# A change to a kernel

A Trainium2 kernel in Tile. Each change is traced through the code before it is run; then its result is given, and at the end why.

## The inputs

From the reference program:

~~~python
kernel_name = 'mk_adj_preln_d2_adj_512_aa432c'
def setup_inputs(seed: int = 0):
    np.random.seed(seed)
    _w = jnp.asarray
    def _rec_inputs():
        import jax
        import jax.numpy as jnp
        _gk = jax.random.key(seed)
        x = -0.0003929 + 0.9999 * jax.random.normal(jax.random.fold_in(_gk, 1), (32, 512, 512), jnp.float32)
        _w = (1.0 + jnp.arange(512, dtype=jnp.float32)) ** -0.5
        _w = _w / _w.mean()
        _pij = jnp.clip(0.03125 * _w[:, None] * _w[None, :], 0.0, 1.0)
        _a = jax.random.uniform(jax.random.fold_in(_gk, 2), (32, 512, 512)) < _pij
        _a = jnp.logical_or(_a, jnp.eye(512, dtype=bool))
        _af = _a.astype(jnp.float32)
        _af = _af * jax.random.uniform(jax.random.fold_in(_gk, 3), (32, 512, 512), jnp.float32, 0.05, 1)
        adj = _af
        _nm = jnp.ones((32, 512), dtype=bool)
        nodemask = jnp.where(_nm, 1.0, 0.0).astype(jnp.float32)
        return x, adj, nodemask
    x, adj, nodemask = _rec_inputs()
    def _L0_gnn_setup():
        import jax, jax.numpy as jnp
        import numpy as np
        EPS = 1e-06
        key = jax.random.key(seed)
        k1, k2, k3 = jax.random.split(key, 3)
        B, N, F, O = (8, 4096, 512, 512)
        x = jax.random.normal(k1, (B, N, F), dtype=jnp.float32)
        adj = jax.random.uniform(k2, (B, N, N), dtype=jnp.float32)
        W = jax.random.normal(k3, (O, 2 * F), dtype=jnp.float32) * (1.0 / np.sqrt(2 * F))
        return {'x': x, 'adj': adj, 'W': W}
    _L0_gnn_all = _L0_gnn_setup()
    _L0_gnn_in = {k: v for k, v in _L0_gnn_all.items() if k in ('W', )}
    del _L0_gnn_all
    def _L1_gnn_setup():
        import jax, jax.numpy as jnp
        import numpy as np
        B, N, IN_DIM, ATT_DIM = (2, 8192, 512, 512)
        key = jax.random.key(seed)
        k1, k2, k3, k4 = jax.random.split(key, 4)
        X = jax.random.normal(k1, (B, N, IN_DIM), dtype=jnp.float32)
        adj = jax.random.uniform(k2, (B, N, N), dtype=jnp.float32)
        mask = jnp.ones((B, N), dtype=jnp.float32)
        Wqk = jax.random.normal(k3, (IN_DIM, 2 * ATT_DIM), dtype=jnp.float32) / np.sqrt(IN_DIM)
        Wv = jax.random.normal(k4, (IN_DIM, IN_DIM), dtype=jnp.float32) / np.sqrt(IN_DIM)
        return {'X': X, 'adj': adj, 'mask': mask, 'Wqk': Wqk, 'Wv': Wv}
    _L1_gnn_all = _L1_gnn_setup()
    _L1_gnn_in = {k: v for k, v in _L1_gnn_all.items() if k in ('Wqk', 'Wv', )}
    del _L1_gnn_all
    return {
        "x": x,
        "adj": adj,
        "nodemask": nodemask,
        "L0_gnn_W": _L0_gnn_in["W"],
        "L1_gnn_Wqk": _L1_gnn_in["Wqk"],
        "L1_gnn_Wv": _L1_gnn_in["Wv"],
    }
~~~

## The kernel

This version passes the check below.

~~~python
import math
from contextlib import ExitStack
import concourse.bass as bass
import concourse.tile as tile
from concourse import mybir
from concourse.bass import ts
from concourse.masks import make_identity
from concourse._compat import with_exitstack
from concourse.bass_isa import ReduceOp
F32 = mybir.dt.float32
AF = mybir.ActivationFunctionType
ALU = mybir.AluOpType
AX = mybir.AxisListType
P = 128
DEG_EPS = 1e-6
LN_EPS = 1e-5
@with_exitstack
def kernel_body(
    ctx: ExitStack,
    tc: tile.TileContext,
    x: bass.AP,
    adj: bass.AP,
    nodemask: bass.AP,
    w0: bass.AP,
    wqk: bass.AP,
    wv: bass.AP,
    out: bass.AP,
):
    nc = tc.nc
    B, N, F = x.shape
    C = N // P
    H = F // 2
    Q = 4
    R = 32
    assert N == F == 512 and w0.shape[0] == F and wv.shape[1] == F
    scale = 1.0 / math.sqrt(wqk.shape[1] // 2)
    const = ctx.enter_context(tc.tile_pool(name="const", bufs=1))
    big = ctx.enter_context(tc.tile_pool(name="big", bufs=1))
    small = ctx.enter_context(tc.tile_pool(name="small", bufs=2))
    dram = ctx.enter_context(tc.tile_pool(name="dram", bufs=2, space=bass.MemoryType.DRAM))
    ps_m = ctx.enter_context(tc.tile_pool(name="ps_m", bufs=8, space=bass.MemoryType.PSUM))
    LEFT = {1: 0, 2: 1, 3: 2, 4: 3, 5: 4, 6: 5, 7: 6}
    RIGHT = {1: 0, 2: 2, 3: 3, 4: 1, 5: 4, 6: 5, 7: 6}
    def slots(tag, bufs, name, pool=None):
        return (pool or big).tile([P, 7, 2, H], F32, tag=tag, bufs=bufs, name=name)
    def block(name):
        return big.tile([P, 2, H], F32, tag="tmp", bufs=5, name=name)
    def mm_tile(name):
        return ps_m.tile([P, 2, H], F32, tag="m", name=name)
    def add(o, a, b):
        nc.vector.tensor_tensor(o, a, b, op=ALU.add)
    def sub(o, a, b):
        nc.vector.tensor_tensor(o, a, b, op=ALU.subtract)
    def copy(o, i):
        nc.scalar.activation(o, i, AF.Copy)
    def left_sums(t):
        def s(i):
            return t[:, i, :, :]
        return [
            lambda: add(s(4), s(2), s(3)), lambda: sub(s(6), s(0), s(2)),
            lambda: sub(s(5), s(4), s(0)), lambda: sub(s(2), s(1), s(5)),
        ]
    def right_sums(t):
        def s(i):
            return t[:, i, :, :]
        return [
            lambda: sub(s(4), s(1), s(0)), lambda: sub(s(6), s(3), s(1)),
            lambda: sub(s(5), s(3), s(4)), lambda: sub(s(1), s(2), s(5)),
        ]
    def both(f, g):
        return lambda: (f(), g())
    def product(name, terms, place, finish):
        def m(k, p, first):
            n = 0
            for lt, rt in terms:
                for rc in range(2):
                    for dk in range(2):
                        nc.tensor.matmul(
                            p[:, rc, :],
                            lt[:, LEFT[k], dk, ts(rc, P)],
                            rt[:, RIGHT[k], dk, :],
                            start=first and n == 0,
                            stop=True,
                            skip_group_check=True,
                        )
                        n += 1
                yield
        pp = mm_tile(f"pp_{name}")
        yield from m(1, pp, True)
        c11 = place(0, 0)
        copy(c11, pp)
        pr = mm_tile(f"pr_{name}")
        yield from m(2, pr, True)
        finish(0, 0, c11, pr, c11)
        yield from m(6, pp, False)
        c12 = place(0, 1)
        copy(c12, pp)
        pq = mm_tile(f"pq_{name}")
        yield from m(5, pq, True)
        m5 = block(f"m5_{name}")
        copy(m5, pq)
        yield from m(7, pp, False)
        c22 = place(1, 1)
        copy(c22, pp)
        finish(1, 1, c22, m5, c22)
        yield from m(3, pq, False)
        finish(0, 1, c12, pq, c12)
        yield from m(4, pp, False)
        finish(1, 0, None, pp, None)
    def run(order, products, plan):
        for n, k in enumerate(order):
            p = products[k]
            if p is not None:
                next(p)
            for f in plan.get(n, []):
                f()
            if p is not None and k not in order[n + 1:]:
                assert next(p, "end") == "end"
    PAIR = [0, 0, 1, 0, 1, 0, 1, 0, 1, 0, 1, 0, 1, 1]
    SINGLE = [0] * 14
    def by_rows(src):
        t = src.rearrange("(q c r) f -> q r c f", q=Q, c=C)
        return [t[q] for q in range(Q)]
    def load_rows(t, src):
        for q, rows in enumerate(by_rows(src)):
            nc.sync.dma_start(out=t[q * R:(q + 1) * R, :, :], in_=rows)
    def half_rows(src, h, name):
        t = big.tile([P, 2, 512], F32, tag="n", bufs=3, name=name)
        for q, rows in enumerate(by_rows(src)):
            nc.sync.dma_start(out=t[q * R:(q + 1) * R, :, :], in_=rows[:, 2 * h:2 * h + 2, :])
        return t
    def exchange(src, name, t=None, queue=None):
        if t is None:
            t = big.tile([P, 8, P], F32, tag="s", bufs=2, name=name)
        for q in range(Q):
            (queue or nc.sync).dma_start(out=t[q * R:(q + 1) * R, :, :], in_=src[:, :, ts(q, P)].rearrange("k r j -> r k j"))
        return t
    def turn(t, h, dst):
        o = dst[:, 2 * h:2 * h + 2, :, :].rearrange("p a b (k r) -> p k (a b) r", r=R)
        nc.vector.transpose(o, t.rearrange("p k (c r) -> p k c r", r=R))
    mhalf = const.tile([P, C], F32, name="mhalf")
    nc.vector.memset(mhalf, -0.5)
    identity = const.tile([P, P], F32, name="identity")
    make_identity(nc, identity)
    X, HT, AT, DEG, Y, H1M, H1T, U, V, W = ({} for _ in range(10))
    def load_x(b):
        X[b] = big.tile([P, C, 512], F32, tag="x", bufs=2, name=f"x_{b}")
        load_rows(X[b], x[b])
    def norm_tiles(name):
        mv = small.tile([P, C, 2], F32, tag=f"mv{name[0]}", name=f"mv{name}")
        rstd = small.tile([P, C], F32, tag=f"rstd{name[0]}", name=f"rstd{name}")
        nmr = small.tile([P, C], F32, tag=f"nmr{name[0]}", name=f"nmr{name}")
        return mv, rstd, nmr
    def statistics(src, t, c, name):
        st = small.tile([P, 6], F32, tag="st", bufs=4, name=f"st{name}_{c}")
        nc.vector.bn_stats(st, src)
        nc.vector.bn_aggr(t[0][:, c, :], st)
    def variance(t):
        mv, rstd, nmr = t
        nc.vector.tensor_scalar(rstd, mv[:, :, 1], LN_EPS, None, op0=ALU.add)
        nc.gpsimd.tensor_tensor(rstd, rstd, mhalf, op=ALU.pow)
    def shift(t):
        mv, rstd, nmr = t
        nc.vector.scalar_tensor_tensor(nmr, mv[:, :, 0], -1.0, rstd, op0=ALU.mult, op1=ALU.mult)
    def normalize(o, i, t, c):
        nc.scalar.activation(o, i, AF.Relu, scale=t[1][:, c:c + 1], bias=t[2][:, c:c + 1])
    def scratch(tag, name):
        return dram.tile([C, P, 512], F32, tag=tag, name=name)
    def halves(d):
        return d.rearrange("(h c) (q r) j -> h (c q) r j", h=2, q=Q)
    class Turned:
        def __init__(self, tag, b, bufs, held):
            self.d = scratch(f"d{tag}", f"d{tag}_{b}")
            self.tag, self.b, self.bufs, self.held = tag, b, bufs, held
            self.s = {}
        def read(self, h):
            self.s[h] = exchange(halves(self.d)[h], f"s{self.tag}_{self.b}_{h}")
        def turn(self, h):
            if h == 0:
                self.held[self.b] = slots(self.tag, self.bufs, f"{self.tag}_{self.b}")
            turn(self.s.pop(h), h, self.held[self.b])
        def sums(self, i):
            left_sums(self.held[self.b])[i]()
    class FrontH:
        def __init__(self, b):
            self.b = b
            self.to = Turned("hT", b, 1, HT)
            self.t = norm_tiles(f"0_{b}")
            self.n = {}
        def load(self, h):
            self.n[h] = half_rows(x[self.b], h, f"n_{self.b}_{h}")
        def stats(self, c):
            statistics(self.n[c // 2][:, c % 2, :], self.t, c, f"0_{self.b}")
        def write(self, c):
            v = self.n[c // 2][:, c % 2, :]
            normalize(v, v, self.t, c)
            nc.sync.dma_start(out=self.to.d[c], in_=v)
    class FrontA:
        def __init__(self, b):
            self.b = b
            self.to = Turned("aT", b, 2, AT)
            DEG[b] = small.tile([P, C], F32, tag="deg", bufs=4, name=f"deg_{b}")
            self.rdeg = small.tile([P, C], F32, tag="rdeg", name=f"rdeg_{b}")
            self.n = {}
        def load(self, h):
            self.n[h] = half_rows(adj[self.b], h, f"a_{self.b}_{h}")
        def sum(self, c):
            v = self.n[c // 2][:, c % 2, :]
            nc.scalar.activation(v, v, AF.Copy, accum_out=DEG[self.b][:, c:c + 1])
        def degrees(self, h):
            v = DEG[self.b][:, 2 * h:2 * h + 2]
            nc.vector.tensor_scalar(v, v, DEG_EPS, None, op0=ALU.max)
            nc.vector.reciprocal(self.rdeg[:, 2 * h:2 * h + 2], v)
        def write(self, c):
            v = self.n[c // 2][:, c % 2, :]
            nc.scalar.activation(v, v, AF.Copy, scale=self.rdeg[:, c:c + 1])
            nc.sync.dma_start(out=self.to.d[c], in_=v)
    class FrontH1:
        def __init__(self, b):
            self.b = b
            self.to = Turned("h1T", b, 1, H1T)
            self.t = norm_tiles(f"1_{b}")
        def stats(self, c):
            statistics(X[self.b][:, c, :], self.t, c, f"1_{self.b}")
        def rows(self, c):
            return H1M[self.b][:, 2 * (c // 2):2 * (c // 2) + 2, c % 2, :]
        def write(self, c):
            if c == 0:
                H1M[self.b] = slots("h1m", 1, f"h1m_{self.b}")
            normalize(self.rows(c), X[self.b][:, c, :].rearrange("p (a f) -> p a f", a=2), self.t, c)
            nc.sync.dma_start(out=self.to.d[c].rearrange("p (a f) -> p a f", a=2), in_=self.rows(c))
        def mask(self, c):
            nc.scalar.activation(self.rows(c), self.rows(c), AF.Copy, scale=mraw[:, c, self.b:self.b + 1])
        def sums(self, i):
            right_sums(H1M[self.b])[i]()
    def into(t):
        def finish(r, c, o, p, s):
            if s is None:
                copy(t[:, 2 * r + c, :, :], p)
            else:
                add(o, p, s)
        return (lambda r, c: t[:, 2 * r + c, :, :]), finish
    def layer0_y(b):
        y = Y[b] = slots("y", 1, f"y_{b}")
        place, finish = into(y)
        def end(r, c, o, p, s):
            finish(r, c, o, p, s)
            t = right_sums(y)
            if (r, c) == (0, 1):
                for f in t[:3]:
                    f()
            elif (r, c) == (1, 0):
                t[3]()
        return product(f"y_{b}", [(HT[b], w2R)], place, end)
    def layer0_out(b):
        def place(r, c):
            return block(f"o_{b}_{r}{c}")
        def finish(r, c, o, p, s):
            dst = X[b][:, 2 * r:2 * r + 2, ts(c, H)]
            if s is not None:
                add(o, p, s)
                p = o
            nc.vector.scalar_tensor_tensor(dst, p, 0.0, dst, op0=ALU.max, op1=ALU.add)
        return product(f"o_{b}", [(HT[b], w1R), (AT[b], Y[b])], place, finish)
    def layer1_u(b):
        u = U[b] = big.tile([P, 4, 2, H], F32, tag="u", bufs=1, name=f"u_{b}")
        return product(f"u_{b}", [(AT[b], H1M[b])], *into(u))
    def layer1_t(b):
        acc = W[b] = small.tile([P, 2, C], F32, tag="acc", name=f"acc_{b}")
        def place(r, c):
            return block(f"t_{b}_{r}{c}")
        def finish(r, c, o, p, s):
            if s is None:
                o = place(r, c)
            else:
                add(o, p, s)
                p = o
            for rc in range(2):
                nc.vector.scalar_tensor_tensor(
                    o[:, rc, :], p[:, rc, :], 1.0, U[b][:, 2 * r + c, rc, :],
                    op0=ALU.mult, op1=ALU.mult,
                    accum_out=acc[:, c, 2 * r + rc:2 * r + rc + 1],
                )
        return product(f"t_{b}", [(H1T[b], mR)], place, finish)
    def layer1_v(b):
        v = V[b] = big.tile([P, 4, 2, H], F32, tag="v", bufs=1, name=f"v_{b}")
        return product(f"v_{b}", [(H1T[b], vR)], *into(v))
    class Softmax:
        def __init__(self, b):
            self.b = b
            self.w = small.tile([P, C], F32, tag="w", name=f"w_{b}")
            self.e = small.tile([P, C], F32, tag="e", name=f"e_{b}")
            self.sm = small.tile([P, C], F32, tag="sm", name=f"sm_{b}")
            for n in ("top", "gtop", "ntop", "es", "gs", "rs"):
                setattr(self, n, small.tile([P, 1], F32, tag=n, name=f"{n}_{b}"))
        def scores(self):
            acc, w = W.pop(self.b), self.w
            add(w, acc[:, 0, :], acc[:, 1, :])
            nc.vector.tensor_tensor(w, w, DEG[self.b], op=ALU.mult)
            nc.vector.tensor_tensor(w, w, mcol[:, :, self.b], op=ALU.mult)
            nc.vector.tensor_reduce(self.top, w, AX.X, ALU.max)
        def maximum(self):
            nc.gpsimd.partition_all_reduce(self.gtop, self.top, channels=P, reduce_op=ReduceOp.max)
        def exponents(self):
            nc.vector.tensor_scalar(self.ntop, self.gtop, -1.0, None, op0=ALU.mult)
            nc.scalar.activation(self.e, self.w, AF.Exp, bias=self.ntop)
        def row_sum(self):
            nc.vector.tensor_reduce(self.es, self.e, AX.X, ALU.add)
            nc.gpsimd.partition_all_reduce(self.gs, self.es, channels=P, reduce_op=ReduceOp.add)
        def weights(self):
            nc.vector.reciprocal(self.rs, self.gs)
            nc.vector.tensor_scalar(self.sm, self.e, self.rs, None, op0=ALU.mult)
        def apply(self, c):
            o = X[self.b][:, c, :].rearrange("p (a f) -> p a f", a=2)
            nc.vector.scalar_tensor_tensor(
                o, V[self.b][:, 2 * (c // 2):2 * (c // 2) + 2, c % 2, :], self.sm[:, c:c + 1], o,
                op0=ALU.mult, op1=ALU.add,
            )
        def store(self, h):
            for q, dst in enumerate(by_rows(out[self.b])):
                nc.sync.dma_start(
                    out=dst[:, 2 * h:2 * h + 2, :], in_=X[self.b][q * R:(q + 1) * R, 2 * h:2 * h + 2, :]
                )
    w1R, w2R, mR, vR = (slots(n, 1, n, const) for n in ("w1R", "w2R", "mR", "vR"))
    def weight_source(src):
        return src.rearrange("(k r) j -> k r j", r=R)
    def turn_right(t, h, k, dst):
        nc.vector.transpose(
            dst[:, 2 * k + h, :, :].rearrange("p b (k r) -> p k b r", r=R),
            t[:, :, ts(k, 2 * R)].rearrange("p k (c r) -> p k c r", r=R),
        )
    def turn_rows(t, h, dst, ordered):
        t = t.rearrange("p k (a r) -> p k a r", r=R)
        if ordered:
            for q in range(2):
                o = dst.rearrange("p a (c q r) -> p q c a r", c=C, q=Q)[:, 2 * h + q]
                nc.vector.transpose(o, t[:, q * 4:(q + 1) * 4, :, :])
        else:
            nc.vector.transpose(dst[:, :, ts(h, H)].rearrange("p a (k r) -> p k a r", r=R), t)
    mcol = const.tile([P, C, B], F32, name="mcol")
    mraw = const.tile([P, C, B], F32, name="mraw")
    def whole(tag, name):
        return big.tile([P, C, 512], F32, tag=tag, bufs=1, name=name)
    def slot_rows(tag, name):
        t = slots(tag, 1, name)[:, 0:4, :, :].rearrange("p s b f -> p (s b f)")
        return t.rearrange("p (c f) -> p c f", c=C)
    def in_order(t):
        return t.rearrange("p (c q r) -> p q c r", c=C, q=Q)
    def natural(t):
        return t.rearrange("p (q c r) -> p q c r", c=C, q=Q)
    held = {}
    def turn_chunk(src, c, name):
        p = held[name, c] = mm_tile(f"{name}_{c}").rearrange("p a f -> p (a f)")
        for k in range(C):
            nc.tensor.transpose(p[:, ts(k, P)], src[:, ts(k, P)], identity)
    def keep_chunk(dst, c, name):
        copy(
            dst[:, 2 * (c // 2):2 * (c // 2) + 2, :, ts(c % 2, P)],
            held.pop((name, c)).rearrange("p (a b i) -> p a b i", a=2, b=2),
        )
    FH, FA, F1 = {}, {}, {}
    engines = {mybir.EngineType.PE, mybir.EngineType.Activation, mybir.EngineType.DVE, mybir.EngineType.SP}
    def start():
        load_x(0)
        s2 = [exchange(weight_source(w0[:, F:2 * F])[8 * h:8 * h + 8], f"sw2_{h}", queue=nc.scalar) for h in range(2)]
        fa = FA[0] = FrontA(0)
        fa.load(0)
        fa.load(1)
        s1 = exchange(weight_source(w0[:, 0:F]), "sw1", whole("v", "sw1").rearrange("p c (k f) -> p (c k) f", f=P))
        fh = FH[1] = FrontH(1)
        fh.load(0)
        sq = exchange(weight_source(wqk[:, 0:F]), "swq", whole("u", "swq").rearrange("p c (k f) -> p (c k) f", f=P))
        sk = exchange(
            weight_source(wqk[:, F:2 * F]), "swk", slot_rows("h1m", "swk").rearrange("p c (k f) -> p (c k) f", f=P)
        )
        t = norm_tiles("0_0")
        for c in range(C):
            statistics(X[0][:, c, :], t, c, "0_0")
        variance(t)
        shift(t)
        h0 = HT[0] = slots("hT", 1, "hT_0")
        for h in range(2):
            for k in range(2):
                turn_right(s2[h], h, k, w2R)
        for c in range(C):
            v = block(f"h_{c}").rearrange("p a f -> p (a f)")
            nc.scalar.activation(
                in_order(v), natural(X[0][:, c, :]), AF.Relu, scale=t[1][:, c:c + 1], bias=t[2][:, c:c + 1]
            )
            turn_chunk(v, c, "h")
            if c > 0:
                keep_chunk(h0, c - 1, "h")
        keep_chunk(h0, 3, "h")
        for f in right_sums(w2R)[:3] + left_sums(h0)[:3] + right_sums(w2R)[3:] + left_sums(h0)[3:]:
            f()
        a0 = AT[0] = slots("aT", 2, "aT_0")
        rows = {}
        def scale_a(c):
            rows[c] = block(f"a_{c}").rearrange("p a f -> p (a f)")
            nc.scalar.activation(
                in_order(rows[c]), natural(fa.n[c // 2][:, c % 2, :]), AF.Copy, scale=fa.rdeg[:, c:c + 1]
            )
        fa.sum(0)
        fa.sum(1)
        plan = {
            0: [lambda: fa.sum(2), lambda: fa.degrees(0)],
            1: [lambda: turn_right(s1[:, 0:8], 0, 0, w1R), lambda: turn_right(s1[:, 0:8], 0, 1, w1R), lambda: fa.sum(3)],
            2: [lambda: turn_right(s1[:, 8:16], 1, 0, w1R), lambda: turn_right(s1[:, 8:16], 1, 1, w1R),
                lambda: fa.degrees(1), lambda: scale_a(0)],
            3: [right_sums(w1R)[0], right_sums(w1R)[1], lambda: scale_a(1)],
            4: [right_sums(w1R)[2], right_sums(w1R)[3], lambda: scale_a(2), lambda: turn_chunk(rows[0], 0, "a")],
            5: [lambda: keep_chunk(a0, 0, "a"), lambda: turn_chunk(rows[1], 1, "a"), lambda: scale_a(3)],
            6: [lambda: keep_chunk(a0, 1, "a"), lambda: turn_chunk(rows[2], 2, "a")],
        }
        run(SINGLE[:7], [layer0_y(0)], plan)
        fh.load(1)
        fb = FA[1] = FrontA(1)
        fb.load(0)
        mt = block("mask")
        mask_sb = mt[:B, :, :].rearrange("b a f -> b (a f)")
        nc.sync.dma_start(out=mask_sb, in_=nodemask)
        wqT = slot_rows("h1T", "wqT")
        later = {}
        def at(n, f, *args):
            later.setdefault(n, []).append(lambda: f(*args))
        at(0, keep_chunk, a0, 2, "a")
        at(0, turn_chunk, rows[3], 3, "a")
        at(1, keep_chunk, a0, 3, "a")
        for k in range(4):
            at(2 + k // 2, left_sums(a0)[k])
        for c in range(C):
            at(4 + c, fh.stats, c)
            at(9 + c, fh.write, c)
        at(7, variance, fh.t)
        later.setdefault(8, []).append(lambda: shift(fh.t))
        at(5, fb.sum, 0)
        at(6, fb.sum, 1)
        at(6, fb.degrees, 0)
        at(7, fb.write, 0)
        at(8, fb.write, 1)
        def late_weights():
            held["wkT"] = whole("v", "wkT")
        def wv_rows():
            held["wv"] = whole("u", "wv")
            load_rows(held["wv"], wv)
        def wv_right(c):
            copy(
                vR[:, 2 * (c // 2):2 * (c // 2) + 2, c % 2, :], held["wv"][:, c, :].rearrange("p (a f) -> p a f", a=2)
            )
        at(8, turn_rows, sq[:, 0:8], 0, wqT, True)
        at(9, turn_rows, sq[:, 8:16], 1, wqT, True)
        at(9, wv_rows)
        at(10, late_weights)
        at(10, lambda: turn_rows(sk[:, 0:8], 0, held["wkT"], False))
        at(11, lambda: turn_rows(sk[:, 8:16], 1, held["wkT"], False))
        def mask_order():
            held["mk"] = block("mask_by")[:B, :, :].rearrange("b a f -> b (a f)")
            nc.vector.tensor_copy(
                in_order(held["mk"]), natural(mask_sb)
            )
        def mask_turn():
            p = held["pmk"] = mm_tile("pmk").rearrange("p a f -> p (a f)")[:, 0:C * B].rearrange("p (c b) -> p c b", c=C)
            for c in range(C):
                nc.tensor.transpose(p[:, c, :], held["mk"][:, ts(c, P)], identity[:B, :B])
        def mask_keep():
            nc.scalar.activation(mcol, held["pmk"], AF.Copy, scale=scale)
            nc.scalar.activation(mraw, held["pmk"], AF.Copy)
        at(2, mask_order)
        at(3, mask_turn)
        at(4, mask_keep)
        at(13, fh.to.read, 0)
        for c in range(2):
            at(12 + c, wv_right, c)
        run(SINGLE, [layer0_out(0)], later)
        plan = {}
        def at2(n, f, *args):
            plan.setdefault(n, []).append(lambda: f(*args))
        def multiply(d):
            p = held["m", d] = mm_tile(f"pm_{d}")
            for a in range(C):
                nc.tensor.matmul(
                    p.rearrange("p a f -> p (a f)"), wqT[:, a, ts(d, P)], held["wkT"][:, a, :],
                    start=(a == 0), stop=(a == C - 1),
                )
        def keep(d):
            copy(mR[:, 2 * (d // 2):2 * (d // 2) + 2, d % 2, :], held["m", d])
        for d in range(C):
            at2(3 * d, multiply, d)
        at2(0, fh.to.read, 1)
        f = F1[0] = FrontH1(0)
        for c in range(C):
            at2(c // 2, f.stats, c)
        at2(2, variance, f.t)
        at2(3, shift, f.t)
        for c in range(C):
            at2(3 + c, f.write, c)
            at2(7 + c, f.mask, c)
        for d in range(C):
            at2(3 * d + 3, keep, d)
        at2(4, fh.to.turn, 0)
        at2(5, fh.to.turn, 1)
        for k in range(4):
            at2(6 + k, fh.to.sums, k)
            at2(10 + k, f.sums, k)
        at2(4, fb.load, 1)
        f2 = FH[2] = FrontH(2)
        at2(8, f2.load, 0)
        at2(9, f2.load, 1)
        at2(11, f.to.read, 0)
        at2(12, f.to.read, 1)
        at2(13, wv_right, 2)
        at2(13, wv_right, 3)
        run(SINGLE, [None], plan)
        plan.clear()
        t1 = f.to
        at2(0, fb.sum, 2)
        at2(1, fb.sum, 3)
        at2(2, fb.degrees, 1)
        at2(3, fb.write, 2)
        at2(4, fb.write, 3)
        at2(3, t1.turn, 0)
        at2(4, t1.turn, 1)
        at2(4, fb.to.read, 0)
        at2(6, fb.to.read, 1)
        for c in range(C):
            at2(c, f2.stats, c)
            at2(5 + c, f2.write, c)
        at2(4, variance, f2.t)
        plan[5].insert(0, lambda: shift(f2.t))
        at2(7, fb.to.turn, 0)
        at2(9, fb.to.turn, 1)
        for k in range(4):
            at2(10 + k, fb.to.sums, k)
        fc = FA[2] = FrontA(2)
        at2(5, fc.load, 0)
        at2(8, fc.load, 1)
        at2(9, load_x, 1)
        at2(9, fc.sum, 0)
        at2(10, fc.sum, 1)
        at2(10, fc.degrees, 0)
        at2(11, fc.write, 0)
        at2(12, fc.write, 1)
        f3 = FH[3] = FrontH(3)
        at2(12, f3.load, 0)
        at2(12, fc.to.read, 0)
        at2(13, f3.load, 1)
        run(PAIR, [layer0_y(1), layer1_u(0)], plan)
    with tc.manual_schedule(engines=engines):
        start()
        for i in range(1, B + 1):
            plan = {}
            def at(n, f, *args):
                plan.setdefault(n, []).append(lambda: f(*args))
            if i + 1 < B:
                ta, th = FA[i + 1].to, FH[i + 1].to
                n = 1 if i > 1 else 5
                at(1, ta.turn, 0)
                at(n + 2, ta.turn, 1)
                at(3, th.read, 0)
                at(n + 4, th.read, 1)
                for k in range(4):
                    at(n + 3 + k, ta.sums, k)
            if i == 1:
                for c in (2, 3):
                    at(c - 2, FA[2].sum, c)
                    at(c, FA[2].write, c)
                plan[2].insert(0, lambda: FA[2].degrees(1))
                at(3, ta.read, 1)
                for k in range(4):
                    at(k, right_sums(mR)[k])
                    at(4 + k, right_sums(vR)[k])
                    at(10 + k, F1[0].to.sums, k)
            if i + 2 < B:
                f = FH[i + 2]
                for c in range(C):
                    at(6 + c, f.stats, c)
                at(9, variance, f.t)
                at(10, shift, f.t)
                for c in range(C):
                    at(10 + c, f.write, c)
            if i < B:
                run(SINGLE, [layer0_out(i)], plan)
            plan = {}
            if i < B:
                f = F1[i] = FrontH1(i)
                for c in range(C):
                    at(c // 2, f.stats, c)
                at(2, variance, f.t)
                at(3, shift, f.t)
                for c in range(C):
                    at(3 + c, f.write, c)
                    at(7 + c, f.mask, c)
                at(10, f.sums, 0)
                for k in range(1, 4):
                    at(10 + k, f.sums, k)
            if i + 1 < B:
                at(1, th.turn, 0)
                at(2, th.turn, 1)
                for k in range(4):
                    at(5 + k, th.sums, k)
            if i + 2 < B:
                f = FA[i + 2] = FrontA(i + 2)
                at(0, f.load, 0)
                at(1, f.load, 1)
            if i < B:
                at(10, F1[i].to.read, 0)
                at(12, F1[i].to.read, 1)
            if i == B:
                s = Softmax(B - 1)
                for n, f in ((8, s.scores), (9, s.maximum), (10, s.exponents), (11, s.row_sum), (12, s.weights)):
                    at(n, f)
            run(
                PAIR if i < B else sorted(PAIR), [layer1_t(i - 1), layer1_v(i - 1)], plan,
            )
            if i == B:
                for c in range(C):
                    s.apply(c)
                    if c % 2:
                        s.store(c // 2)
                break
            plan = {}
            s = Softmax(i - 1)
            for n, f in ((0, s.scores), (1, s.maximum), (2, s.exponents), (3, s.row_sum), (4, s.weights)):
                at(n, f)
            for c in range(C):
                at(5 + c, s.apply, c)
            at(6, s.store, 0)
            at(8, s.store, 1)
            t1 = F1[i].to
            at(3, t1.turn, 0)
            at(4, t1.turn, 1)
            for k in range(4):
                at(9 + k, t1.sums, k)
            if i + 2 < B:
                f = FA[i + 2]
                for h in range(2):
                    for c in range(2):
                        at(1 + 5 * h + c, f.sum, 2 * h + c)
                        at(4 + 5 * h + c, f.write, 2 * h + c)
                    at(3 + 5 * h, f.degrees, h)
                at(9, f.to.read, 0)
                at(12, f.to.read, 1)
            if i + 1 < B:
                at(11, load_x, i + 1)
            if i + 3 < B:
                f = FH[i + 3] = FrontH(i + 3)
                at(12, f.load, 0)
                at(13, f.load, 1)
            run(PAIR, [layer0_y(i + 1) if i + 1 < B else None, layer1_u(i)], plan)
_INS = ['x', 'adj', 'nodemask', 'L0_gnn_W', 'L1_gnn_Wqk', 'L1_gnn_Wv']
_OUTS = [((32, 512, 512), 'float32')]
def kernel(**inputs):
    import numpy as _np
    import concourse.bacc as _bacc
    import concourse.tile as _tile
    from concourse import mybir as _mybir
    from concourse.bass_utils import run_bass_kernel_spmd as _run
    nc = _bacc.Bacc("TRN2", target_bir_lowering=False, num_devices=1)
    arrays, args = {}, []
    for name in _INS:
        a = _np.ascontiguousarray(inputs[name])
        arrays[f"in_{name}_dram"] = a
        args.append(nc.dram_tensor(f"in_{name}_dram", a.shape, _mybir.dt.from_np(a.dtype), kind="ExternalInput").ap())
    for i, (shape, dtype) in enumerate(_OUTS):
        dt = _mybir.dt.from_np(_np.dtype(dtype))
        args.append(nc.dram_tensor(f"out_{i}_dram", shape, dt, kind="ExternalOutput").ap())
    with _tile.TileContext(nc) as tc:
        kernel_body(tc, *args)
    r = _run(nc, [arrays], core_ids=[0])
    got = tuple(r.results[0][f"out_{i}_dram"] for i in range(len(_OUTS)))
    return got[0]
~~~

## The check

Each version is built for the chip and then run in the instruction-level simulator with its race detector on. The run must end, and the outputs must be finite and agree with the reference within bounds. A version can fail by a data race, a semaphore race, a deadlock, NaN or inf, wrong values, a read of memory that it has not written, or a refusal by the build. The simulator fills memory that was never written with NaN and refuses most reads of bytes that still belong to an earlier tile. Tile gives a tile its slot at its first write; tiles of one tag take their slots in the order in which the code first writes them, while other ready work may be reordered; a deadlock over slots is found when the kernel is built.

## Change 1, to the kernel above

~~~diff
--- before.py
+++ after.py
@@ -129,11 +129,11 @@
         for q, rows in enumerate(by_rows(src)):
             nc.sync.dma_start(out=t[q * R:(q + 1) * R, :, :], in_=rows[:, 2 * h:2 * h + 2, :])
         return t
-    def exchange(src, name, t=None, queue=None):
+    def exchange(src, name, t=None):
         if t is None:
             t = big.tile([P, 8, P], F32, tag="s", bufs=2, name=name)
         for q in range(Q):
-            (queue or nc.sync).dma_start(out=t[q * R:(q + 1) * R, :, :], in_=src[:, :, ts(q, P)].rearrange("k r j -> r k j"))
+            nc.sync.dma_start(out=t[q * R:(q + 1) * R, :, :], in_=src[:, :, ts(q, P)].rearrange("k r j -> r k j"))
         return t
     def turn(t, h, dst):
         o = dst[:, 2 * h:2 * h + 2, :, :].rearrange("p a b (k r) -> p k (a b) r", r=R)
@@ -362,7 +362,7 @@
     engines = {mybir.EngineType.PE, mybir.EngineType.Activation, mybir.EngineType.DVE, mybir.EngineType.SP}
     def start():
         load_x(0)
-        s2 = [exchange(weight_source(w0[:, F:2 * F])[8 * h:8 * h + 8], f"sw2_{h}", queue=nc.scalar) for h in range(2)]
+        s2 = [exchange(weight_source(w0[:, F:2 * F])[8 * h:8 * h + 8], f"sw2_{h}") for h in range(2)]
         fa = FA[0] = FrontA(0)
         fa.load(0)
         fa.load(1)
@@ -478,10 +478,12 @@
         def multiply(d):
             p = held["m", d] = mm_tile(f"pm_{d}")
             for a in range(C):
-                nc.tensor.matmul(
-                    p.rearrange("p a f -> p (a f)"), wqT[:, a, ts(d, P)], held["wkT"][:, a, :],
-                    start=(a == 0), stop=(a == C - 1),
-                )
+                for e in range(C):
+                    nc.tensor.matmul(
+                        p.rearrange("p a f -> p (a f)")[:, ts(e, P)], wqT[:, a, ts(d, P)],
+                        held["wkT"][:, a, ts(e, P)],
+                        start=(a == 0 and e == 0), stop=True, skip_group_check=True,
+                    )
         def keep(d):
             copy(mR[:, 2 * (d // 2):2 * (d // 2) + 2, d % 2, :], held["m", d])
         for d in range(C):
@@ -535,15 +537,8 @@
         at2(5, fc.load, 0)
         at2(8, fc.load, 1)
         at2(9, load_x, 1)
-        at2(9, fc.sum, 0)
-        at2(10, fc.sum, 1)
-        at2(10, fc.degrees, 0)
-        at2(11, fc.write, 0)
-        at2(12, fc.write, 1)
         f3 = FH[3] = FrontH(3)
         at2(12, f3.load, 0)
-        at2(12, fc.to.read, 0)
-        at2(13, f3.load, 1)
         run(PAIR, [layer0_y(1), layer1_u(0)], plan)
     with tc.manual_schedule(engines=engines):
         start()
@@ -551,25 +546,29 @@
             plan = {}
             def at(n, f, *args):
                 plan.setdefault(n, []).append(lambda: f(*args))
-            if i + 1 < B:
-                ta, th = FA[i + 1].to, FH[i + 1].to
-                n = 1 if i > 1 else 5
-                at(1, ta.turn, 0)
-                at(n + 2, ta.turn, 1)
-                at(3, th.read, 0)
-                at(n + 4, th.read, 1)
-                for k in range(4):
-                    at(n + 3 + k, ta.sums, k)
             if i == 1:
-                for c in (2, 3):
-                    at(c - 2, FA[2].sum, c)
-                    at(c, FA[2].write, c)
-                plan[2].insert(0, lambda: FA[2].degrees(1))
-                at(3, ta.read, 1)
+                f, ta, th = FA[2], FA[2].to, FH[2].to
+                for h in range(2):
+                    for c in range(2):
+                        at(3 * h + c, f.sum, 2 * h + c)
+                        at(3 * h + c + 2, f.write, 2 * h + c)
+                    plan[3 * h + 2].insert(0, lambda h=h: FA[2].degrees(h))
+                    at(5 + 3 * h, ta.read, h)
+                    at(9 + 3 * h, ta.turn, h)
+                    at(10 + 3 * h, th.read, h)
+                at(4, FH[3].load, 1)
                 for k in range(4):
                     at(k, right_sums(mR)[k])
                     at(4 + k, right_sums(vR)[k])
                     at(10 + k, F1[0].to.sums, k)
+            elif i + 1 < B:
+                ta, th = FA[i + 1].to, FH[i + 1].to
+                at(1, ta.turn, 0)
+                at(3, ta.turn, 1)
+                at(3, th.read, 0)
+                at(5, th.read, 1)
+                for k in range(4):
+                    at(4 + k, ta.sums, k)
             if i + 2 < B:
                 f = FH[i + 2]
                 for c in range(C):
@@ -594,8 +593,9 @@
                 for k in range(1, 4):
                     at(10 + k, f.sums, k)
             if i + 1 < B:
-                at(1, th.turn, 0)
-                at(2, th.turn, 1)
+                n = 1 if i > 1 else 3
+                at(n, th.turn, 0)
+                at(n + 1, th.turn, 1)
                 for k in range(4):
                     at(5 + k, th.sums, k)
             if i + 2 < B:
@@ -626,6 +626,9 @@
                 at(5 + c, s.apply, c)
             at(6, s.store, 0)
             at(8, s.store, 1)
+            if i == 1:
+                for k in range(4):
+                    at(5 + k, FA[2].to.sums, k)
             t1 = F1[i].to
             at(3, t1.turn, 0)
             at(4, t1.turn, 1)
~~~

### Trace

1. Hunks.
- a. `exchange` loses `queue`; the `sw2` loads (tag `s`) move from the ACT queue to SP.
- b. `multiply`: four 128-column matmuls per `a` into one PSUM tile of tag `m`, `start` only at a=0, e=0.
- c. Last run of `start` (S3) loses `fc.sum/degrees/write`, `fc.to.read 0` and `f3.load 1` (tags `n`, `s`, `deg`, `rdeg`, `daT`).
- d. First run of i=1 (A1) gains FA[2]'s sums and writes of chunks 0 and 1, `degrees(0)`, `ta.read 0` and `FH[3].load 1`.
- e. Second run of i=1 (B1): `th.turn` moves to steps 3, 4.
- f. Third run of i=1 (C1): `FA[2].to.sums` at steps 5 to 8.

2. Hunk a. SP order: x_0, sw2_0, sw2_1, a_0_0, a_0_1, sw1, n_1_0, swq, swk. Tag `s` takes 2 of 2 slots, tag `n` 3 of 3; none of these DMAs waits for a slot. They are plain fp32 copies without cast or transpose, legal on SP.

3. Hunk b. The tile `[P, 2, H]` fp32 is 2048 bytes per partition, one bank. The Trainium skill, "PSUM — Partial Sum Buffer", states that a first matmul clears the written-bits of the whole bank on the quadrants written, and that later ones overwrite where the bit is clear and add where it is set, provided the column sets are disjoint.
- a=0, e=0: 128 output partitions, all four quadrants cleared, columns 0:128 written.
- a=0, e=1..3: bits clear, overwrite columns 128:512.
- a=1..3: bits set, accumulate.
Operands are `wqT[:, a, ts(d, P)]` [128,128] and `wkT[:, a, ts(e, P)]` [128,128], both SBUF. Each column block receives the sum over four `a`, the same product as before.

4. Hunk d, plan keys. h=0: `sum 0` at 0, `write 0` at 2, `sum 1` at 1, `write 1` at 3; `plan[2]` exists and becomes [degrees(0), write 0]. h=1: `sum 2` at 3, `write 2` at 5, `sum 3` at 4, `write 3` at 6; `plan[5]` held [ta.read 0, write 2] and becomes [degrees(1), ta.read 0, write 2]. Further: `ta.read` at 5 and 8, `ta.turn` at 9 and 12, `th.read` at 10 and 13. `at` binds arguments at the call and `lambda h=h` binds h. All keys are at most 13.

5. Are reads of the `daT` scratch preceded by writes? `halves(d)[0]` is `d[0], d[1]`, written at steps 2, 3, read at 5. Half 1 is `d[2], d[3]`, written at 5, 6, read at 8. `degrees(0)` at 2 follows sums at 0, 1; `degrees(1)` at 5 follows sums at 3, 4. `th.read` takes `dhT_2`, written by `f2.write` in S3 steps 5 to 8. DRAM tag `daT`: daT_2 is first written at A1 step 2, daT_3 in C1 step 4; daT_1 was last read in S3 step 6.

6. Tag `n`, 3 slots.
- S3: n_2_0 is released by `f2.write 1` at step 6, n_2_1 at step 8, a_1_1 at step 4.
- `fc.load 0` at 5 (live: n_2_0, n_2_1, a_2_0). `fc.load 1` at 8 takes n_2_0's slot. `f3.load 0` at 12 takes n_2_1's. Live at the end: a_2_0, a_2_1, n_3_0.
- A1 step 4: `FH[3].load 1` needs a fourth; a_2_0's last access is the DMA of `write 1` at step 3, earlier on the SP queue, depending on ACT `write 1` and DVE `degrees(0)`, both earlier in code.
- `f.stats` of FH[3] at 6..9; chunks 2, 3 read `n[1]`, set at step 4. Writes at 10..13.
- B1: a_3_0 at step 0 and a_3_1 at step 1; a_2_1 was released at A1 step 6, n_3_0 at 11, n_3_1 at 13. Every release precedes its claim in code order.

7. Tag `s`, 2 slots.
- S3: h1T_0 halves turned at 3, 4; saT_1_0 read 4, turned 7; saT_1_1 read 6, turned 9. Empty at the end.
- A1: saT_2_0 at 5, saT_2_1 at 8 (2 live); turn 0 at 9 frees one; shT_2_0 at 10; turn 1 at 12 frees one; shT_2_1 at 13.
- B1: `th.turn` at 3, 4 free both; `F1[1].to.read` at 10, 12; turned in C1 at 3, 4; `FA[3].to.read` at C1 9, 12; turned in A2 at 1, 3, where `th.read 0` at 3 and `th.read 1` at 5 follow.
The count never exceeds 2, and each `self.s.pop(h)` follows its `read`.

8. Tag `aT`, 2 slots. aT_2 is first written at A1 step 9. aT_0 was last read by `layer1_u(0)` in S3; aT_1 is live through C1. The slot of aT_0 is free by then.

9. Hunk f. Who reads the sums of aT_2, slots 4, 6, 5 and the rewritten 2? C1 runs `layer0_y(2)` on `HT[2]` and `layer1_u(1)` on `AT[1]`; neither touches AT[2]. Its first reader is `layer0_out(2)` in A2, after the sums at C1 steps 5 to 8. Is it summed twice or never? The `elif` branch is skipped for i=1, and for i=2 it sums `FA[3].to`; so exactly once, in order k=0..3, after both turns. `sums` reads `self.held[self.b]`, AT[2], set at A1 step 9. `FA[2]` is bound at plan time.

10. Hunk e. hT has 1 slot; hT_1 is last read by `layer0_out(1)` in A1, so the first write of hT_2 at B1 step 3 finds it released. `th.sums` at 5..8 follow the turn at 4; `layer0_y(2)` reads in C1. `th` is bound in the `if i == 1` branch as `FH[2].to`. For i=2..30 the `elif` gives 1, 3, 3, 5, 4+k, equal to the old n=1 values; i=31, 32 skip it.

11. Small tags. `rdeg` has 2 slots: rdeg_2 is first written at A1 step 2, rdeg_0 being long released; rdeg_3 at C1 step 3, rdeg_1 released in S3 step 4. `deg` has 4: deg_2 at A1 step 0, deg_3 in C1, deg_4 in C2 step 1, after `scores` of batch 0 read deg_0 in C1 step 0.

12. Engine neighbours. With PE, ACT, DVE and SP under `manual_schedule`, the danger is a waiting instruction ahead of its releaser, or of work that its releaser depends on, on one queue. Steps 6 to 8 and 10 show each slot claim placed later in code than the last access of the tile it replaces. Semaphores are generated by Tile; the diff writes none by hand. No tile shape or `bufs` changes, so space is unchanged.

13. Weighing. No missing write, double sum, slot cycle or illegal operand was found. The riskiest new accesses are the shared-bank accumulation, closed by `start=(a == 0 and e == 0)` with disjoint `ts(e, P)` columns, and `at(4, FH[3].load, 1)`, closed by `write 1` at step 3 releasing a_2_0. The version is expected to pass.

Verdict before the run: it passes the check (chance of passing: 92 in 100).

### Result

The version passed the check. It also gave the right result on a Trainium2 chip.

## Why change 1 passed

A near version deadlocked:

~~~text
DeadlockException: Deadlock detected!
Tile n_3_1_760 (needed by I-761, InstDMACopy from kernel.py::130) is waiting for a slot of tag 'n' of pool 'big' (bufs=3); all of that tag's slots are held by a_2_0_672, a_2_1_707, n_3_0_749.
If the tiles on a line above must be live at the same time, raise bufs= for their tag or give some of them another tag.
  line 670, in kernel: with _tile.TileContext(nc) as tc:
~~~

From that version to this one:

~~~diff
--- before.py
+++ after.py
@@ -540,5 +540,4 @@
         f3 = FH[3] = FrontH(3)
         at2(12, f3.load, 0)
-        at2(13, f3.load, 1)
         run(PAIR, [layer0_y(1), layer1_u(0)], plan)
     with tc.manual_schedule(engines=engines):
@@ -558,4 +557,5 @@
                     at(9 + 3 * h, ta.turn, h)
                     at(10 + 3 * h, th.read, h)
+                at(4, FH[3].load, 1)
                 for k in range(4):
                     at(k, right_sums(mR)[k])
~~~

The tightest place is tag `n`, `bufs=3`. The change moves FA[2]'s sums and writes of chunks 0 and 1 out of the last run of `start`, so that run ends with all three slots held: a_2_0 (`fc.load` at step 5), a_2_1 (step 8) and n_3_0 (step 12). These are the three holders that the message names.

The near version kept `at2(13, f3.load, 1)`, so n_3_1 asked for a fourth slot. Each holder's last access is the `nc.sync.dma_start(out=self.to.d[c], in_=v)` in `write`, which stands later in code and on the same SP queue as the waiting load. SP is in the `manual_schedule` set, which likely keeps those DMAs behind it. Tile found the deadlock while building, so no program came out.

In the original kernel the same line was safe: `fc.write` 0 and 1 at steps 11 and 12 freed a_2_0 first.

Here `at(4, FH[3].load, 1)` follows FA[2]'s `write` of chunk 1 at step 3 (3·0+1+2), the last access of a_2_0. The load still precedes the `stats` of chunk 2 at step 8.

The rule comes from the code and the message: in this kernel's `manual_schedule` block, a claim on a full tag must follow the access that frees a slot where the two share a queue.

The split `multiply` holds through `start=(a == 0 and e == 0)` with disjoint columns, an idiom given in the Trainium skill, "PSUM — Partial Sum Buffer".

The trace in hindsight. Step 6 decided it: it counted a_2_0, a_2_1 and n_3_0 live at the end of `start`, the set that the near version's message names, and found `write 1` at step 3 ahead of the load at step 4. Step 12 rested on `manual_schedule` keeping code order per engine, whose definition is not printed; the near version's deadlock agrees with that reading. The right result on the chip supports step 3's single `start` per bank.

To carry over. When a change delays the last readers of tiles in a tag with few slots, recount the live tiles at every later load of that tag, unchanged lines included. Check that the access which frees a slot stands ahead of the load on the queue they share.
